# Moving source-side block counts into the first aggregation pass, and the ranking masks onto ScalarE

A Trainium2 kernel in raw Bass, reviewed for correctness before it was run.

## The reference

~~~python
import numpy as np
import jax
import jax.numpy as jnp
def _softmax(x, axis=-1):
    return jax.nn.softmax(x, axis=axis)
def _gelu(x):
    return jax.nn.gelu(x, approximate=True)
def _silu(x):
    return jax.nn.silu(x)
def _sigmoid(x):
    return jax.nn.sigmoid(x)
def _layernorm(x, axis=-1, eps=1e-05):
    m = jnp.mean(x, axis=axis, keepdims=True)
    v = jnp.var(x, axis=axis, keepdims=True)
    return (x - m) / jnp.sqrt(v + eps)
def _scatter_add(tgt, idx, src, axis=0):
    return tgt.at[idx].add(src)
def _segment_sum(src, seg, n):
    return jax.ops.segment_sum(src, seg, n)
kernel_name = 'mk_gnn_resnorm_d2_gnn_r8_f81ab7'
def setup_inputs(seed: int=0):
    np.random.seed(seed)
    _w = jnp.asarray
    def _rec_inputs():
        import jax
        import jax.numpy as jnp
        _gk = jax.random.key(seed)
        x = -6.415e-05 + 1 * jax.random.normal(jax.random.fold_in(_gk, 1), (6250, 256), jnp.float32)
        _s = jax.random.randint(jax.random.fold_in(_gk, 2), (50000,), 0, 6250, jnp.int32)
        _d = jax.random.randint(jax.random.fold_in(_gk, 3), (50000,), 0, 6250, jnp.int32)
        _loop = jnp.arange(6250, dtype=jnp.int32)
        src = jnp.concatenate([_s, _d, _loop])
        dst = jnp.concatenate([_d, _s, _loop])
        _o = jnp.argsort(dst, stable=True)
        src = src[_o]
        dst = dst[_o]
        edge_weight = jax.random.uniform(jax.random.fold_in(_gk, 13), (106250,), jnp.float32, 0.0, 0.999998)
        edge_weight_n2 = jax.random.uniform(jax.random.fold_in(_gk, 14), (106250,), jnp.float32, 0.0, 0.999998)
        return (x, src, dst, edge_weight, edge_weight_n2)
    x, src, dst, edge_weight, edge_weight_n2 = _rec_inputs()
    def _L0_gnn_setup():
        import jax, jax.numpy as jnp
        import numpy as np
        EPS = 1e-05
        def layer_norm(x, w, b):
            mu = jnp.mean(x, axis=-1, keepdims=True)
            d = x - mu
            var = jnp.mean(d * d, axis=-1, keepdims=True)
            return d * jax.lax.rsqrt(var + EPS) * w + b
        key = jax.random.key(seed)
        ks = jax.random.split(key, 16)
        N, E, D, B = (5000, 40000, 256, 64)
        s = 1.0 / np.sqrt(D)
        inp = {'node': jax.random.normal(ks[0], (N, D), dtype=jnp.float32), 'edge_index': jax.random.randint(ks[1], (2, E), 0, N, dtype=jnp.int32), 'edge_attr': jax.random.uniform(ks[2], (E,), dtype=jnp.float32), 'batch_ptr': jnp.sort(jax.random.randint(ks[3], (B + 1,), 0, N, dtype=jnp.int32)), 'W_rel': jax.random.normal(ks[4], (D, D), dtype=jnp.float32) * s, 'b_rel': jnp.zeros((D,), dtype=jnp.float32), 'W_root': jax.random.normal(ks[5], (D, D), dtype=jnp.float32) * s, 'ln1_w': jnp.ones((D,), dtype=jnp.float32), 'ln1_b': jnp.zeros((D,), dtype=jnp.float32), 'W1': jax.random.normal(ks[6], (D, D), dtype=jnp.float32) * s, 'b1': jnp.zeros((D,), dtype=jnp.float32), 'ln2_w': jnp.ones((D,), dtype=jnp.float32), 'ln2_b': jnp.zeros((D,), dtype=jnp.float32), 'W2': jax.random.normal(ks[7], (D, D), dtype=jnp.float32) * s, 'b2': jnp.zeros((D,), dtype=jnp.float32)}
        return inp
    _L0_gnn_all = _L0_gnn_setup()
    _L0_gnn_in = {k: v for k, v in _L0_gnn_all.items() if k in ('batch_ptr', 'W_rel', 'b_rel', 'W_root', 'ln1_w', 'ln1_b', 'W1', 'b1', 'ln2_w', 'ln2_b', 'W2', 'b2')}
    del _L0_gnn_all
    def _L1_gnn_setup():
        import jax, jax.numpy as jnp
        import numpy as np
        N_NODES = 12500
        N_EDGES = 100000
        DIM = 256
        EPS = 1e-05
        key = jax.random.key(seed)
        ks = jax.random.split(key, 12)
        H = DIM
        s = 1.0 / np.sqrt(H)
        s2 = 1.0 / np.sqrt(2 * H)
        return {'feat': jax.random.normal(ks[0], (N_NODES, DIM), dtype=jnp.float32), 'src': jax.random.randint(ks[1], (N_EDGES,), 0, N_NODES, dtype=jnp.int32), 'dst': jax.random.randint(ks[2], (N_EDGES,), 0, N_NODES, dtype=jnp.int32), 'iw': jax.random.uniform(ks[3], (N_EDGES,), dtype=jnp.float32), 'ow': jax.random.uniform(ks[4], (N_EDGES,), dtype=jnp.float32), 'gamma': jnp.ones((DIM,), jnp.float32), 'beta': jnp.zeros((DIM,), jnp.float32), 'W_in': jax.random.uniform(ks[5], (H, H), jnp.float32, -s, s), 'b_in': jax.random.uniform(ks[6], (H,), jnp.float32, -s, s), 'W_out': jax.random.uniform(ks[7], (H, H), jnp.float32, -s, s), 'b_out': jax.random.uniform(ks[8], (H,), jnp.float32, -s, s), 'W_x2i': jax.random.uniform(ks[9], (2 * H, 2 * H), jnp.float32, -s2, s2), 'b_x2i': jax.random.uniform(ks[10], (2 * H,), jnp.float32, -s2, s2), 'W_h2h': jax.random.uniform(ks[11], (H, 2 * H), jnp.float32, -s, s)}
    _L1_gnn_all = _L1_gnn_setup()
    _L1_gnn_in = {k: v for k, v in _L1_gnn_all.items() if k in ('gamma', 'beta', 'W_in', 'b_in', 'W_out', 'b_out', 'W_x2i', 'b_x2i', 'W_h2h')}
    del _L1_gnn_all
    return {'x': x, 'src': src, 'dst': dst, 'edge_weight': edge_weight, 'edge_weight_n2': edge_weight_n2, 'L0_gnn_batch_ptr': _L0_gnn_in['batch_ptr'], 'L0_gnn_W_rel': _L0_gnn_in['W_rel'], 'L0_gnn_b_rel': _L0_gnn_in['b_rel'], 'L0_gnn_W_root': _L0_gnn_in['W_root'], 'L0_gnn_ln1_w': _L0_gnn_in['ln1_w'], 'L0_gnn_ln1_b': _L0_gnn_in['ln1_b'], 'L0_gnn_W1': _L0_gnn_in['W1'], 'L0_gnn_b1': _L0_gnn_in['b1'], 'L0_gnn_ln2_w': _L0_gnn_in['ln2_w'], 'L0_gnn_ln2_b': _L0_gnn_in['ln2_b'], 'L0_gnn_W2': _L0_gnn_in['W2'], 'L0_gnn_b2': _L0_gnn_in['b2'], 'L1_gnn_gamma': _L1_gnn_in['gamma'], 'L1_gnn_beta': _L1_gnn_in['beta'], 'L1_gnn_W_in': _L1_gnn_in['W_in'], 'L1_gnn_b_in': _L1_gnn_in['b_in'], 'L1_gnn_W_out': _L1_gnn_in['W_out'], 'L1_gnn_b_out': _L1_gnn_in['b_out'], 'L1_gnn_W_x2i': _L1_gnn_in['W_x2i'], 'L1_gnn_b_x2i': _L1_gnn_in['b_x2i'], 'L1_gnn_W_h2h': _L1_gnn_in['W_h2h']}
def reference(x, src, dst, edge_weight, edge_weight_n2, L0_gnn_batch_ptr, L0_gnn_W_rel, L0_gnn_b_rel, L0_gnn_W_root, L0_gnn_ln1_w, L0_gnn_ln1_b, L0_gnn_W1, L0_gnn_b1, L0_gnn_ln2_w, L0_gnn_ln2_b, L0_gnn_W2, L0_gnn_b2, L1_gnn_gamma, L1_gnn_beta, L1_gnn_W_in, L1_gnn_b_in, L1_gnn_W_out, L1_gnn_b_out, L1_gnn_W_x2i, L1_gnn_b_x2i, L1_gnn_W_h2h):
    import jax
    import jax.numpy as jnp
    def _L0_gnn_ref(node, edge_index, edge_attr, batch_ptr, W_rel, b_rel, W_root, ln1_w, ln1_b, W1, b1, ln2_w, ln2_b, W2, b2):
        import jax, jax.numpy as jnp
        import numpy as np
        EPS = 1e-05
        def layer_norm(x, w, b):
            mu = jnp.mean(x, axis=-1, keepdims=True)
            d = x - mu
            var = jnp.mean(d * d, axis=-1, keepdims=True)
            return d * jax.lax.rsqrt(var + EPS) * w + b
        N = node.shape[0]
        src, dst = (edge_index[0], edge_index[1])
        msg = node[src] * edge_attr[:, None]
        agg = jax.ops.segment_sum(msg, dst, num_segments=N)
        cnt = jax.ops.segment_sum(jnp.ones_like(edge_attr), dst, num_segments=N)
        agg = agg / jnp.maximum(cnt, 1.0)[:, None]
        h = agg @ W_rel.T + b_rel + node @ W_root.T
        h = jax.nn.relu(layer_norm(h @ W1.T + b1, ln1_w, ln1_b))
        h = jax.nn.relu(layer_norm(h @ W2.T + b2, ln2_w, ln2_b))
        return h
    def _L1_gnn_ref(feat, src, dst, iw, ow, gamma, beta, W_in, b_in, W_out, b_out, W_x2i, b_x2i, W_h2h):
        import jax, jax.numpy as jnp
        import numpy as np
        N_NODES = 12500
        N_EDGES = 100000
        DIM = 256
        EPS = 1e-05
        N = feat.shape[0]
        num_steps = 1
        mean = jnp.mean(feat, axis=0)
        var = jnp.var(feat, axis=0)
        h = (feat - mean) * jax.lax.rsqrt(var + EPS) * gamma + beta
        for _ in range(num_steps):
            feat_in = h @ W_in + b_in
            feat_out = h @ W_out + b_out
            a_in = jax.ops.segment_sum(feat_in[src] * iw[:, None], dst, num_segments=N)
            a_out = jax.ops.segment_sum(feat_out[dst] * ow[:, None], src, num_segments=N)
            a = jnp.concatenate((a_in, a_out), axis=1)
            xi = a @ W_x2i + b_x2i
            hh = h @ W_h2h
            i_i, i_n = jnp.split(xi, 2, axis=1)
            h_i, h_n = jnp.split(hh, 2, axis=1)
            input_gate = jax.nn.sigmoid(i_i + h_i)
            new_gate = jnp.tanh(i_n + h_n)
            h = new_gate + input_gate * (h - new_gate)
        return h
    edge_index = jnp.stack([src, dst])
    x = _layernorm(x + _L0_gnn_ref(x, edge_index, edge_weight, L0_gnn_batch_ptr, L0_gnn_W_rel, L0_gnn_b_rel, L0_gnn_W_root, L0_gnn_ln1_w, L0_gnn_ln1_b, L0_gnn_W1, L0_gnn_b1, L0_gnn_ln2_w, L0_gnn_ln2_b, L0_gnn_W2, L0_gnn_b2), axis=-1)
    x = _layernorm(x + _L1_gnn_ref(x, src, dst, edge_weight, edge_weight_n2, L1_gnn_gamma, L1_gnn_beta, L1_gnn_W_in, L1_gnn_b_in, L1_gnn_W_out, L1_gnn_b_out, L1_gnn_W_x2i, L1_gnn_b_x2i, L1_gnn_W_h2h), axis=-1)
    return x
_drawn_inputs = setup_inputs
def setup_inputs(seed=0):
    import zlib
    import numpy as np
    out = dict(_drawn_inputs(seed))
    spreads = {'L0_gnn_b_rel': (0.0, 0.1),
     'L0_gnn_ln1_w': (1.0, 0.2),
     'L0_gnn_ln1_b': (0.0, 0.1),
     'L0_gnn_b1': (0.0, 0.1),
     'L0_gnn_ln2_w': (1.0, 0.2),
     'L0_gnn_ln2_b': (0.0, 0.1),
     'L0_gnn_b2': (0.0, 0.1),
     'L1_gnn_gamma': (1.0, 0.2),
     'L1_gnn_beta': (0.0, 0.1)}
    factors = {'L1_gnn_b_x2i': 7.408}
    for name, (base, spread) in spreads.items():
        noise = np.random.default_rng([zlib.crc32(name.encode()), seed]).standard_normal(out[name].shape)
        drawn = base * np.exp(spread * noise) if base else spread * noise
        out[name] = jnp.asarray(drawn.astype(out[name].dtype))
    for name, factor in factors.items():
        out[name] = (out[name] * factor).astype(out[name].dtype)
    return out
~~~

## The kernel before

This version passed the check below.

Parts that the change does not touch are left out, as marked.

~~~python
import concourse.bass as bass
from concourse import mybir
from contextlib import ExitStack
F32 = mybir.dt.float32
I32 = mybir.dt.int32
BF16 = mybir.dt.bfloat16
ALU = mybir.AluOpType
ACT = mybir.ActivationFunctionType
AX = mybir.AxisListType
ENG = mybir.EngineType
N = 6250
E = 106250
D = 256
P = 128
EPS = 1e-5
NB = -(-N // P)
NP = NB * P
LAST = N - (NB - 1) * P
UN = 8
NC = -(-E // (P * 2 * UN)) * 2 * UN
NS = -(-(NC + NB - 1) // (2 * UN)) * 2 * UN
IT = NS // (2 * UN)
TJ = -(-(NS + 12) // P)
TW = TJ * P
F = 3
AW = D + 2
KT = D // P
RING = 4
HOTS = 8
LAG = 6
AHEAD = 12
SG = 4
NR = NS + 16
BW = 56
assert BW >= IT >= NB
def build(nc, a, out):
    ctx = ExitStack()
    with ctx:
        def sb(name, shape, dt=F32):
            return ctx.enter_context(nc.sbuf_tensor(name, shape, dt))
        sems = []
        def sem(name):
            s = ctx.enter_context(nc.semaphore(name))
            sems.append(s)
            return s
        y_dram = nc.dram_tensor("y_nodes", (NP, D), F32, kind="Internal").ap()
        part_dram = nc.dram_tensor("gate_parts", (NP, 2 * D), F32, kind="Internal").ap()
        list_dram = {k: nc.dram_tensor(f"{k}_list", (P * NS, F), I32, kind="Internal").ap() for k in ("dst", "src")}
# ... lines 49 to 142 left out
        ps = [ctx.enter_context(nc.psum_tensor(f"ps{k}", [P, 512], F32)) for k in range(8)]
# ... lines 144 to 175 left out
        C_MSG, C_MM, C_ADD = 2 * UN, RING, RING
# ... lines 177 to 211 left out
        def tile_loads_r(sp, t, h):
            sp.wait_ge(d["o_stats"], t - 1)
            sp.dma_start(xs[:, h, :], a["x"][bass.ds(t * P, P), :]).then_inc(d[f"xs_loaded{h}"], 16)
            sp.dma_start(xT[:, h, :].rearrange("p (t n) -> p t n", t=KT),
                         a["xT"][:, :, bass.ds(t * P, P)]).then_inc(d[f"xs_loaded{h}"], 16)
        def y_store(sp, t, h):
            sp.wait_ge(d["y_ready"], t + 1)
            sp.dma_start(y_dram[bass.ds(t * P, P), :], yo[:, h, :]).then_inc(d[f"y_stored{h}"], 16)
        def p_load(sp, t):
            sp.dma_start(p_y, y_dram[bass.ds(t * P, P), :]).then_inc(d["p_y_loaded"], 16)
        def p_store(sp, t):
            sp.wait_ge(d["p_out_ready"], t + 2)
            sp.dma_start(part_dram[bass.ds(t * P, P), :], p_out).then_inc(d["p_out_stored"], 16)
            sp.wait_ge(d["p_out_stored"], 16 * t + 16)
            sp.sem_inc(d["p_out_free"], 1)
        def f_load(sp, t, q):
            sp.dma_start(yt[:, q, :], y_dram[bass.ds(t * P, P), :]).then_inc(d[f"f_loaded{q}"], 16)
            sp.dma_start(part[:, q, :], part_dram[bass.ds(t * P, P), :]).then_inc(d[f"f_loaded{q}"], 16)
        def out_store(sp, t, h):
            sp.wait_ge(d["f_out"], t + 1)
            sp.dma_start(out[bass.ds(t * P, P), :], fo[:, h, :]).then_inc(d[f"out_stored{h}"], 16)
        @block.sync
        def _(sp):
# ... lines 235 to 252 left out
            y_store(sp, NB - 1, 0)
            sp.wait_ge(s_exp, 2 * IT)
            reload_list(sp, "src")
            sp.wait_ge(d["y_stored0"], 16 * ((NB + 1) // 2))
# ... lines 257 to 281 left out
        def scatter_pool(pool, k):
# ... lines 283 to 285 left out
            def body(i):
                for h in range(2):
                    c = 2 * UN * i + UN * h
                    ge_(pool, s_sct[k][h], 16 * UN * i)
                    nc.gpsimd.tensor_copy(sc_s[:, h, :, :], src[:, bass.ds(c, UN), :]).then_inc(s_stg[k], 1)
                    nc.gpsimd.tensor_copy(pos_s[:, h, :], pos_i[:, bass.ds(c, UN)]).then_inc(s_stg[k], 1)
                    wait_apart(pool, s_stg[k], 4 * i + 2 * h + 2)
                    for j in range(UN):
                        nc.gpsimd.indirect_dma_start(
                            out=list_dram[k], out_offset=bass.IndirectOffsetOnAxis(ap=pos_s[:, h, j:j + 1], axis=0),
                            in_=sc_s[:, h, j, :], in_offset=None).then_inc(s_sct[k][h], 16)
            body(0)
            with pool.Fori(1, NC // (2 * UN)) as i:
# ... lines 299 to 313 left out
        def _(pool):
# ... lines 315 to 340 left out
            uns = pool.value_load(flag_i[0:1, 0:1], min_val=0, max_val=1)
            with pool.If(uns > 0):
                scatter_pool(pool, "dst")
            gather_pool(pool, a["x"], 0)
# ... lines 345 to 349 left out
            gather_pool(pool, y_dram, 2)
            def h_tile(t, q):
                pool.wait_ge(d[f"f_loaded{q}"], 8 * (t - q) + 32)
                nc.gpsimd.tensor_tensor(hh[:, q, :], yt[:, q, :], st_row[:, 0, :], ALU.mult).then_inc(s_hm, 1)
                pool.wait_ge(s_hm, t + 1)
                nc.gpsimd.tensor_tensor(hh[:, q, :], hh[:, q, :], st_row[:, 1, :], ALU.add).then_inc(d["h_ready"], 1)
            def rstd(t, h):
                pool.wait_ge(d["f_stats"], t + 3)
                nc.gpsimd.tensor_tensor(rsd[:, 4 + h:5 + h], mv[:, h, 1:2], epsc[:, :], ALU.add).then_inc(s_ve, 1)
                pool.wait_ge(s_ve, t + 1)
                nc.gpsimd.tensor_tensor(rsd[:, 6 + h:7 + h], rsd[:, 4 + h:5 + h], mhalf[:, :], ALU.pow).then_inc(d["f_rstd"], 1)
            pool.wait_ge(d["bn_rows_copied"], 1)
            h_tile(0, 0)
            h_tile(1, 1)
            def four(i):
                for u in range(4):
                    t = 4 * i + u
                    if not isinstance(t, int) or t + 2 < NB:
                        h_tile(t + 2, (u + 2) % 4)
                    rstd(t, u % 2)
            with pool.Fori(0, (NB - 1) // 4 - 1) as i:
                four(i)
            four((NB - 1) // 4 - 1)
            rstd(NB - 1, 0)
        def scale_act(act, phase, first=0, end=IT, extra=None):
            with act.Fori(first, end) as i:
                for s in range(2 * UN):
                    t = 2 * UN * i + s
                    act.wait_ge(s_gat[s], 16 * (IT * phase) + 16 * i + 16)
                    act.wait_ge(s_mm, phase * NS + t + 1)
                    nc.scalar.activation(msg[:, s % RING, 0:D + 1], g_row[:, s, :], ACT.Copy,
                                         scale=rec_s[:, s // UN, s % UN, 2:3].bitcast(F32)).then_inc(s_msg, 1)
                    if extra is not None:
                        extra(i, s)
        @block.scalar
        def _(act):
            raw_loads = [
                (wrel, a["W_rel"].rearrange("(t p) n -> p t n", p=P)),
                (wroot, a["W_root"].rearrange("(t p) n -> p t n", p=P)),
                (w1T, a["W1T"].rearrange("(t p) n -> p t n", p=P)),
                (w2T[:, :, :], a["W2T"].rearrange("(t p) n -> p t n", p=P)),
                (winT, a["W_inT"].rearrange("(t p) n -> p t n", p=P)),
                (woutT, a["W_outT"].rearrange("(t p) n -> p t n", p=P)),
                (wx, a["W_x2i"].rearrange("(t p) n -> p t n", p=P)),
                (wh[:, :, :], a["W_h2h"].rearrange("(t p) n -> p t n", p=P)),
                (brl[:, :], a["b_rel"]), (bio[:, 0, :], a["b_in"]), (bio[:, 1, :], a["b_out"]),
                (gb[:, 0, :], a["gamma"]), (gb[:, 1, :], a["beta"]), (bx[0:1, :], a["b_x2i"]),
                (b1r, a["b1"])]
            for k, n in enumerate(("ln1_w", "ln1_b", "ln2_w", "ln2_b", "b2")):
                raw_loads.append((rows[:, k, :], a[n].broadcast_to((P, D))))
            for t, v in raw_loads:
                act.dma_start(t, v).then_inc(s_wt, 16)
            def signs(first, end):
                with act.Fori(first, end) as b:
                    nc.scalar.activation(sign_o, blk["src"], ACT.Sign, bias=half_b[:, bass.ds(b, 1)],
                                         accum_out=sgn[:, bass.ds(b, 1)]).then_inc(s_sgn, 1)
                    act.wait_ge(s_sgn, b + 1)
            act.wait_ge(s_blk, 1)
            signs(0, 9)
            act.wait_ge(s_cst, 1)
            act.wait_ge(s_one, 1)
            act.wait_ge(s_wt, 16 * 20)
            nc.scalar.copy(sel3[:, 0, :, 0], bio[:, 0, :])
            nc.scalar.copy(sel3[:, 1, :, 1], bio[:, 1, :])
            for k in range(KT):
                ins = nc.scalar.activation(brb[:, k, :], ones[:, :], ACT.Copy, scale=brl[:, k:k + 1])
            ins.then_inc(s_fwc, 1)
            fused = [wP[:, :, :].rearrange("p t n -> p (t n)"), wQ[:, :, :].rearrange("p t n -> p (t n)"), cb[:, :],
                     b1w[:, 0, :], b1w[:, 1, :], b2w[:, 0, :], b2w[:, 1, :], r3[:, :]]
            for n, o in enumerate(fused):
                act.wait_ge(s_fw, n + 1)
                nc.scalar.copy(o, ps[4 + n % 2][0:o.shape[0], 0:o.shape[1]]).then_inc(s_fwc, 1)
            signs(9, NB)
            scale_act(act, 0)
            def a_tile(t, h):
                act.wait_ge(d["rc_ready"], t + 1)
                act.wait_ge(d["agg_transposed"], t + 1)
                nc.scalar.activation(aggS[:, h, :], acc_a[:, bass.ds(t * AW, D)], ACT.Copy,
                                     scale=rsd[:, h:h + 1]).then_inc(d["agg_scaled"], 1)
                act.wait_ge(d["agg_transposed"], t + 3)
                act.wait_ge(d["z1_ready"], t + 1)
                nc.scalar.copy(aggT[:, h, :], ps[0][:, 0:D]).then_inc(d["aggT_copied"], 1)
                act.wait_ge(d["z1_stats"], t + 1)
                nc.scalar.activation(rsd[:, 2 + h:3 + h], mv[:, h, 1:2], ACT.Sqrt, bias=epsc[:, 0:1]).then_inc(d["z1_std"], 1)
            def b_tile(t, h):
                act.wait_ge(d["z1_norm"], t + 1)
                nc.scalar.activation(u1[:, h, :], u1[:, h, :], ACT.Relu).then_inc(d["r1_relu"], 1)
                act.wait_ge(d["r1_transposed"], t + 1)
                act.wait_ge(d["z2_ready"], t + 1)
                nc.scalar.copy(rT[:, h, :], ps[2][:, 0:D]).then_inc(d["rT_copied"], 1)
                act.wait_ge(d["z2_stats"], t + 1)
                nc.scalar.activation(rsd[:, 4 + h:5 + h], mv[:, 2 + h, 1:2], ACT.Sqrt, bias=epsc[:, 0:1]).then_inc(d["z2_std"], 1)
                act.wait_ge(d["o_stats"], t + 1)
                nc.scalar.activation(rsd[:, 6 + h:7 + h], mv[:, 4 + h, 1:2], ACT.Sqrt, bias=epsc[:, 0:1]).then_inc(d["o_std"], 1)
            a_tile(0, 0)
            def pair(i):
                for h in (1, 0):
                    a_tile(2 * i + (2 - h), h)
# ... lines 448 to 450 left out
            act.wait_ge(d["bn_stats_ready"], 1)
            nc.scalar.activation(rsd[:, 8:8 + KT], fst[:, :, 1], ACT.Sqrt, bias=epsc[:, 0:1]).then_inc(d["bn_std"], 1)
            act.wait_ge(s_gdt, 1)
            scale_act(act, 1)
            def p_act(t, s):
                if s == 1:
                    act.wait_ge(s_rec, NS + AHEAD + NS // SG + 3)
                    act.wait_ge(s_add, C_ADD + 2 * NS)
                    act.wait_ge(d["p_transposed"], t + 1)
                    nc.scalar.copy(p_s1, acc_a[:, bass.ds(t * AW, D)]).then_inc(d["p_s1_staged"], 1)
                if s == 6:
                    act.wait_ge(d["p_transposed"], t + 2)
                    act.wait_ge(d["p_product"], t + 1)
                    nc.scalar.copy(p_yT, ps[4][:, 0:D])
                    nc.scalar.copy(p_s1T, ps[4][:, D:2 * D]).then_inc(d["p_copied"], 1)
                if s == 15:
                    act.wait_ge(d["p_product"], t + 2)
                    act.wait_ge(d["p_out_free"], t + 1)
                    nc.scalar.copy(p_out, ps[5][:, :]).then_inc(d["p_out_ready"], 1)
            scale_act(act, 2, 0, NB, p_act)
            scale_act(act, 2, NB, IT)
            def s_tile(t, h):
                ge_(act, d["f_transposed"], t - 1)
                nc.scalar.copy(s2S[:, h, :], acc_b[:, bass.ds(t * AW, D)]).then_inc(d["s2_staged"], 1)
            def c_tile(t, h):
                act.wait_ge(d["f_transposed"], t + 1)
# ... lines 477 to 498 left out
            g_tile(NB - 1, 0)
        def steps_pe(pe, phase, first=0, end=IT, extra=None):
            with pe.Fori(first, end) as i:
                for s in range(2 * UN):
                    t = 2 * UN * i + s
# ... lines 504 to 506 left out
                    nc.tensor.matmul(ps[s % RING][:, 0:AW], oneh[:, s % HOTS, :], msg[:, s % RING, :],
                                     start=True, stop=True).then_inc(s_mm, 1)
                    if extra is not None:
                        extra(i, s)
        @block.tensor
        def _(pe):
            pe.wait_ge(s_cst, 1)
            def totals(n):
                pe.wait_ge(s_cnt, n + 1)
                nc.tensor.matmul(ps[6][:, 0:BW], ones[:, :], cnt[:, :], start=True, stop=True)
                nc.tensor.matmul(ps[6][:, 64:64 + BW], ltri[:, :], cnt[:, :], start=True, stop=True).then_inc(s_tot, 1)
                if n == 0:
                    pe.wait_ge(s_flt, 1)
                    nc.tensor.matmul(ps[6][:, 128:129], ones[:, :], bad[:, :], start=True, stop=True).then_inc(s_tot, 1)
                pe.wait_ge(s_tr, n + 1)
                for j in range(TJ):
                    last = nc.tensor.matmul(ps[6 + j // 4][:, j % 4 * P:(j % 4 + 1) * P],
                                            stp[:, TJ + j:TJ + j + 1].broadcast_to((P, P)), ident[:, :], start=True, stop=True)
                for j in range(TJ if n == 0 else 0):
                    last = nc.tensor.matmul(ps[2 + j // 4][0:1, j % 4 * P:(j % 4 + 1) * P], stp[:, j:j + 1], ident[:, :],
                                            start=True, stop=True)
                last.then_inc(s_trd, 1)
            pe.wait_ge(s_wt, 16 * 20)
            pe.wait_ge(s_fwc, 1)
            for q, lhs in enumerate((wrel, wroot)):
                for m in range(KT):
                    for k in range(KT):
                        last = nc.tensor.matmul(ps[4 + q][:, m * D:(m + 1) * D], lhs[:, k, m * P:(m + 1) * P], w1T[:, k, :],
                                                start=(k == 0), stop=(k == KT - 1))
                last.then_inc(s_fw, 1)
            pe.wait_ge(s_fwc, 2)
            for k in range(KT):
                nc.tensor.matmul(ps[4][:, 0:D], brb[:, k, :], w1T[:, k, :], start=(k == 0), stop=False)
            nc.tensor.matmul(ps[4][:, 0:D], ones[0:1, :], b1r, start=False, stop=True).then_inc(s_fw, 1)
            for n in range(2 * KT):
                q, m = n // KT, n % KT
                pe.wait_ge(s_fwc, 3 + n)
                for k in range(KT):
                    last = nc.tensor.matmul(ps[4 + (n + 1) % 2][:, :], (winT, woutT)[q][:, k, m * P:(m + 1) * P], wx[:, q * KT + k, :],
                                            start=(k == 0), stop=(k == KT - 1))
                last.then_inc(s_fw, 1)
            pe.wait_ge(s_fwc, 3 + 2 * KT)
            for q in range(2):
                for k in range(KT):
                    nc.tensor.matmul(ps[4 + (2 * KT + 1) % 2][0:3, :], sel3[:, q, k, :], wx[:, q * KT + k, :], start=(q == 0 and k == 0), stop=False)
            nc.tensor.matmul(ps[4 + (2 * KT + 1) % 2][0:3, :], one3[0:1, :], bx[0:1, :], start=False, stop=True).then_inc(s_fw, 1)
            totals(0)
            steps_pe(pe, 0, 0, 1)
            totals(1)
            steps_pe(pe, 0, 1, IT)
            def a_tile(t, h):
                pe.wait_ge(d["agg_scaled"], t + 1)
                pe.wait_ge(d["aggT_copied"], t + 1)
                for k in range(KT):
                    last = nc.tensor.transpose(ps[0][:, k * P:(k + 1) * P], aggS[:, h, k * P:(k + 1) * P], ident[:, :])
                last.then_inc(d["agg_transposed"], 1)
                pe.wait_ge(d[f"xs_loaded{h}"], 16 * t + (16 if h else 32))
                pe.wait_ge(d["aggT_copied"], t + 2)
                pe.wait_ge(d["z1_stats"], t)
                for k in range(KT):
                    nc.tensor.matmul(ps[1][:, 0:D], xT[:, h, k * P:(k + 1) * P], wQ[:, k, :], start=(k == 0), stop=False)
                for k in range(KT):
                    last = nc.tensor.matmul(ps[1][:, 0:D], aggT[:, h, k * P:(k + 1) * P], wP[:, k, :], start=False, stop=(k == KT - 1))
                last.then_inc(d["z1_ready"], 1)
            def b_tile(t, h):
                pe.wait_ge(d["r1_relu"], t + 1)
                pe.wait_ge(d["rT_copied"], t)
                for k in range(KT):
                    last = nc.tensor.transpose(ps[2][:, k * P:(k + 1) * P], u1[:, h, k * P:(k + 1) * P], ident[:, :])
                last.then_inc(d["r1_transposed"], 1)
                pe.wait_ge(d["rT_copied"], t + 1)
                pe.wait_ge(d["z2_stats"], t)
                for k in range(KT):
                    last = nc.tensor.matmul(ps[3][:, 0:D], rT[:, h, k * P:(k + 1) * P], w2T[:, k, :], start=(k == 0), stop=(k == KT - 1))
# ... lines 581 to 594 left out
            for q in range(2):
                for k in range(KT):
                    last = nc.tensor.matmul(ps[5][:, q * D + k * P:q * D + (k + 1) * P], spread[q][:, k, :], ident[:, :],
                                            start=True, stop=True)
            n = 0
            for q, wt in enumerate((b1w, b2w, wh)):
# ... lines 601 to 604 left out
            pe.wait_ge(s_gdt, 1)
            steps_pe(pe, 1)
            def p_pe(t, s):
                if s == 4:
                    pe.wait_ge(d["p_y_loaded"], 16 * t + 16)
                    pe.wait_ge(d["p_s1_staged"], t + 1)
                    pe.wait_ge(d["p_copied"], t + 1)
                    for q, v in enumerate((p_y, p_s1)):
                        for k in range(KT):
# ... lines 614 to 616 left out
                for n, (lhs, wt, k) in enumerate([(l, w, k) for l, w in ((p_yT, wh), (p_s1T, b1w)) for k in range(KT)]):
                    if s == 8 + n:
                        if n == 0:
                            pe.wait_ge(d["p_copied"], t + 2)
                            pe.wait_ge(d["p_out_ready"], t + 1)
                        last = nc.tensor.matmul(ps[5][:, :], lhs[:, k * P:(k + 1) * P], wt[:, k, :],
                                                start=(n == 0), stop=(n == 2 * KT - 1))
                        if n == 2 * KT - 1:
                            last.then_inc(d["p_product"], 1)
            steps_pe(pe, 2, 0, NB, p_pe)
            steps_pe(pe, 2, NB, IT)
            def c_tile(t, h):
                ge_(pe, d["f_copied_act"], t - 1)
# ... lines 630 to 635 left out
            def m_tile(t, h, q):
                pe.wait_ge(d[f"f_loaded{q}"], 8 * (t - q) + 32)
                pe.wait_ge(d["gates_ready"], t + 1)
                nc.tensor.matmul(ps[2 + h][:, :], ident[:, :], part[:, q, :], start=True, stop=False)
                pe.wait_ge(d["f_copied_act"], t + 1)
                pe.wait_ge(d["f_copied_dve"], t + 1)
                for k in range(KT):
                    nc.tensor.matmul(ps[2 + h][:, :], s2T[:, h, k * P:(k + 1) * P], b2w[:, k, :], start=False, stop=False)
                nc.tensor.matmul(ps[2 + h][:, :], r3T[:, h, :], r3[:, :], start=False, stop=True).then_inc(d["f_product"], 1)
            c_tile(0, 0)
            def four(i):
# ... lines 647 to 649 left out
            four(0)
            with pe.Fori(1, (NB - 1) // 4) as i:
                four(i)
            m_tile(NB - 1, 0, (NB - 1) % 4)
        @block.vector
        def _(dve):
            v = nc.vector
            chain = [0, 0]
            def link(ins, apart=False):
                chain[0] += 1
                ins.then_inc(s_dve, 1)
                if apart:
                    wait_apart(dve, s_dve, chain[1] + chain[0])
                else:
                    dve.wait_ge(s_dve, chain[1] + chain[0])
            class looped:
                def __init__(self, n, per):
                    self.n, self.per = n, per
                def start(self, i):
                    self.at = chain[0]
                    chain[1] = i * self.per
                def end(self):
                    assert chain[0] - self.at == self.per, (chain[0] - self.at)
                    chain[0] = self.at + self.n * self.per
                    chain[1] = 0
            for s, c in ((s_msg, C_MSG), (s_mm, C_MM), (s_add, C_ADD), (d["agg_transposed"], 2),
                         (d["z1_ready"], 2), (d["z2_ready"], 2), (d["aggT_copied"], 1), (d["f_stats"], 2),
                         (d["f_product"], 2), (d["gates_ready"], 2), (d["p_transposed"], 1), (d["p_product"], 1),
                         (d["p_out_free"], 1), (d["p_out_ready"], 1), (d["p_copied"], 1)):
                dve.sem_inc(s, c)
            dve.wait_ge(s_cst, 1)
            v.tensor_copy(node_f[:, :], node_i[:, :])
            v.tensor_copy(blk_f[:, :], blk_i[:, :])
            v.tensor_copy(t_f[:, :], t_i[:, :])
            v.memset(cnt[:, :], 0.0)
            v.memset(sgn[:, :], 0.0)
            v.memset(off["dst"][:, :], 0.0)
            v.memset(off["src"][:, :], 0.0)
            v.memset(stp[:, :], 0.0)
            v.memset(tw[:, :, :], 0.0)
            link(v.memset(rank_p, 0.0))
            v.memset(one3[0:1, 2:3], 1.0).then_inc(s_one, 1)
            link(v.tensor_scalar(half_b[:, :], blk_f[:, :], -1.0, 0.5, ALU.mult, ALU.add))
            link(v.tensor_scalar(one_b[:, :], blk_f[:, :], -1.0, None, ALU.mult))
            def records(k, key_i, row_i, wt):
                r = lists()[k][0]
                link(v.tensor_copy(r[:, 0:NC, 0], row_i))
                if k == "dst":
                    link(v.tensor_copy(r[:, 0:NC, 1].bitcast(F32), key_i))
                else:
                    link(v.tensor_single_scalar(shr, key_i, P - 1, ALU.bitwise_and))
                    link(v.tensor_copy(r[:, 0:NC, 1].bitcast(F32), shr))
                link(v.tensor_copy(r[:, 0:NC, 2].bitcast(F32), wt))
            def counts(k, first, n):
                for u in range(n):
                    link(v.tensor_scalar(hits, blk[k], blk_f[:, bass.ds(first + u, 1)], None, ALU.is_equal, ALU.add,
                                         accum_out=cnt[:, bass.ds(first + u, 1)]))
            def blocks_of(k, key_i):
                link(v.tensor_single_scalar(shr, key_i, 7, ALU.arith_shift_right))
                link(v.tensor_copy(blk[k], shr))
            def shifted(o, x):
                link(v.tensor_copy(twi[:, :], x))
                link(v.tensor_single_scalar(twi[:, :], twi[:, :], 7, ALU.arith_shift_right))
                link(v.tensor_copy(o, twi[:, :]))
            def step_tables(k, n):
                T = lambda q: tw[:, q, :]
                tot, nsA, ns, inc, first, D_, E_, fc, lc, tmp = (T(q) for q in range(10))
                link(v.tensor_copy(tot, ps[6][:, 0:BW]))
                link(v.tensor_scalar(tmp, tot, 127.0, None, ALU.add))
                shifted(nsA, tmp)
                if k == "dst":
                    link(v.tensor_tensor_scan(E_, tot, tot, 0.0, ALU.add, ALU.max))
                    link(v.tensor_tensor(tmp, E_, tot, ALU.subtract))
                    shifted(fc, tmp)
                    link(v.tensor_scalar(tmp, E_, 1.0, None, ALU.subtract))
                    shifted(lc, tmp)
                    link(v.tensor_tensor(ns, lc, fc, ALU.subtract))
                    link(v.tensor_scalar(tmp, tot, 1.0, None, ALU.min))
                    link(v.scalar_tensor_tensor(ns, ns, 1.0, tmp, ALU.add, ALU.mult))
                    link(v.tensor_tensor(tmp, nsA, ns, ALU.subtract))
                    link(v.scalar_tensor_tensor(ns, tmp, flag[:, 0:1], ns, ALU.mult, ALU.add))
                else:
                    link(v.tensor_copy(ns, nsA))
                link(v.tensor_tensor_scan(inc, ns, ns, 0.0, ALU.add, ALU.max))
                link(v.tensor_tensor(first, inc, ns, ALU.subtract))
                link(v.scalar_tensor_tensor(off[k][:, 0:BW], first, float(P), ps[6][:, 64:64 + BW], ALU.mult, ALU.add))
                gt = ge[:, :, :]
                link(v.tensor_tensor(gt, t_f[:, :].unsqueeze(2).broadcast_to((P, TJ, NB - 1)),
# ... lines 738 to 760 left out
                link(v.memset(bad[:, :], 0.0))
            def rank_block(k, b):
                link(v.tensor_scalar(mask, blk[k], blk_f[:, bass.ds(b, 1)], None, ALU.is_equal))
                link(v.tensor_tensor_scan(scan, mask, mask, off[k][:, bass.ds(b, 1)], ALU.add, ALU.max), True)
# ... lines 765 to 778 left out
            CU = 7
# ... lines 780 to 815 left out
            def sum_steps(k, acc, phase, ranges):
# ... lines 817 to 821 left out
                def stage_one(chunk, slot):
                    v.tensor_copy(rec_s[:, slot // UN, slot % UN, :],
                                  rec_a[:, bass.ds(chunk, 1), :].rearrange("p o f -> p (o f)")).then_inc(s_rec, 1)
                def stage_some(t, slot):
                    src = rec_b if k == "dst" else rec_a
                    v.tensor_copy(rec_s[:, slot // UN, slot % UN:slot % UN + SG, :], src[:, bass.ds(t, SG), :]).then_inc(s_rec, 1)
                def hot(t, slot):
                    node = rec_s[:, slot // UN, slot % UN, 1:2].bitcast(F32)
                    o = oneh[:, slot % HOTS, :]
                    if k == "dst":
                        v.tensor_scalar(o, node_f[:, :], step_n[:, bass.ds(t, 1)], node, ALU.add, ALU.is_equal).then_inc(s_oh, 1)
                    else:
                        v.tensor_scalar(o, node_f[:, :], node, None, ALU.is_equal).then_inc(s_oh, 1)
                if phase == 0:
                    dve.wait_ge(s_dead, 32)
# ... lines 837 to 846 left out
                def body(i):
                    for h in range(2):
# ... lines 849 to 852 left out
                        for j in range(UN):
                            t = UN * g + j
                            s = UN * h + j
                            if phase == 0 and j == 0:
                                dve.wait_ge(s_rec, t + UN)
                                v.tensor_copy(rec_b[:, bass.ds(t, UN), :], rec_s[:, h, :, :]).then_inc(s_exp, 1)
                            dve.wait_ge(s_mm, phase * NS + t + LAG - HOTS + 1 + RING)
                            if phase == 0:
                                dve.wait_ge(s_rec, t + LAG + 1)
                            else:
                                dve.wait_ge(s_rec, staged + 4 * i + (s + LAG) // SG + 1)
                            hot(t + LAG, (s + LAG) % (2 * UN))
                            if phase == 0:
                                if j == UN - (AHEAD - UN):
                                    dve.wait_ge(s_exp, g + 1)
                                stage_one(chunks[j], (s + AHEAD) % (2 * UN))
                            elif (s + LAG) % SG == 0:
                                stage_some(t + LAG + SG, (s + LAG + SG) % (2 * UN))
                            dve.wait_ge(s_add, phase * NS + t + RING)
                            dve.wait_ge(s_mm, phase * NS + t + RING + 1)
                            o = acc[:, bass.ds(blocks[j] * AW, AW)]
                            v.tensor_tensor(o, o, ps[s % RING][:, 0:AW], ALU.add).then_inc(s_add, 1)
                for first, end, extra, per, after in ranges:
                    lp = looped(end - first, per)
                    with dve.Fori(first, end) as i:
                        lp.start(i - first if first else i)
                        body(i)
                        if extra is not None:
                            extra(i)
                        lp.end()
                    if after is not None:
                        after()
            def src_tables():
                dve.wait_ge(s_sgn, NB)
                link(v.tensor_scalar(sgn[:, 0:NB], sgn[:, 0:NB], float(NC), 0.5, ALU.add, ALU.mult))
                link(v.tensor_tensor(cnt[:, 0:NB], sgn[:, 0:NB], sgn[:, 1:NB + 1], ALU.subtract))
                dve.sem_inc(s_cnt, 1)
                dve.wait_ge(s_tot, 3)
                step_tables("src", 1)
            def src_records():
                dve.wait_ge(s_in["w2"], 16)
                records("src", src_i, dst_i, w2_f)
            dve.wait_ge(s_az, 2)
            sum_steps("dst", acc_a, 0, (
                (0, 1, None, 0, src_tables),
                (1, NB + 1, lambda i: rank_block("src", i - 1), 3, src_records),
                (NB + 1, IT, None, 0, None)))
            positions("src")
            def norm(o, z, q, w, b, rs):
                link(v.reciprocal(rsd[:, rs:rs + 1], rsd[:, rs:rs + 1]))
                link(v.scalar_tensor_tensor(z, z, mv[:, q, 0:1], w, ALU.subtract, ALU.mult))
                return v.scalar_tensor_tensor(o, z, rsd[:, rs:rs + 1], b, ALU.mult, ALU.add)
            def count_tile(t, h):
                ge_(dve, d["agg_scaled"], t)
                link(v.tensor_scalar(rsd[:, h:h + 1], acc_a[:, bass.ds(t * AW + D + 1, 1)], 1.0, None, ALU.max))
                v.reciprocal(rsd[:, h:h + 1], rsd[:, h:h + 1]).then_inc(d["rc_ready"], 1)
            def a_tile(t, h):
                count_tile(t, h)
                dve.wait_ge(d["z1_ready"], t + 3)
                link(v.tensor_tensor(zs1, ps[1][:, 0:D], cb[:, :], ALU.add))
                link(v.bn_stats(st6[:, h, :], zs1), True)
                v.bn_aggr(mv[:, h, :], st6[:, h, :]).then_inc(d["z1_stats"], 1)
                dve.wait_ge(d["z1_std"], t + 1)
                ge_(dve, d["r1_transposed"], t - 1)
                norm(u1[:, h, :], zs1, h, rows[:, 0, :], rows[:, 1, :], 2 + h).then_inc(d["z1_norm"], 1)
            def b_tile(t, h):
                dve.wait_ge(d["z2_ready"], t + 3)
                link(v.tensor_tensor(zs2, ps[3][:, 0:D], rows[:, 4, :], ALU.add))
                link(v.bn_stats(st6[:, 2 + h, :], zs2), True)
                v.bn_aggr(mv[:, 2 + h, :], st6[:, 2 + h, :]).then_inc(d["z2_stats"], 1)
                dve.wait_ge(d["z2_std"], t + 1)
                link(norm(zs2, zs2, 2 + h, rows[:, 2, :], rows[:, 3, :], 4 + h))
                link(v.scalar_tensor_tensor(zs2, zs2, 0.0, xs[:, h, :], ALU.max, ALU.add))
                link(v.bn_stats(st6[:, 4 + h, :], zs2), True)
                v.bn_aggr(mv[:, 4 + h, :], st6[:, 4 + h, :]).then_inc(d["o_stats"], 1)
                dve.wait_ge(d["o_std"], t + 1)
# ... lines 929 to 931 left out
            def y_stats(t, last):
                dve.wait_ge(d["y_transposed"], t + 1)
                m = LAST if last else P
                for k in range(KT):
                    ins = v.bn_stats(stats[:, k, bass.ds(t, 1), :].rearrange("p o c -> p (o c)"), ps[4][:, k * P:k * P + m])
                ins.then_inc(d["y_statted"], 1)
            PER = 2 * (1 + 2 + 2 + 2 + 3 + 1 + 1 + 1)
# ... lines 939 to 945 left out
            lp = looped((NB - 1) // 2 - 1, PER)
            with dve.Fori(1, (NB - 1) // 2) as i:
                lp.start(i - 1)
                pair(i)
                lp.end()
            b_tile(NB - 1, 0)
            y_stats(NB - 1, True)
            dve.wait_ge(d["y_statted"], NB)
            for k in range(KT):
# ... lines 955 to 988 left out
            def s_tile(t, h):
                ge_(dve, d["f_transposed"], t - 1)
                v.tensor_copy(rs3s[:, h, :], rs3[:, bass.ds(t, 1), :].rearrange("p o c -> p (o c)")).then_inc(d["rs3_staged"], 1)
            def c_tile(t, h):
                dve.wait_ge(d["f_transposed"], t + 1)
# ... lines 994 to 1033 left out
def kernel(**inputs):
# ... lines 1035 to 1063 left out
    ins = {k: nc.dram_tensor(k, v.shape, mybir.dt.from_np(v.dtype), kind="ExternalInput").ap() for k, v in arrays.items()}
    out = nc.dram_tensor("out", (N, D), F32, kind="ExternalOutput").ap()
# ... lines 1066 to 1069 left out
~~~

## The change

The change takes source-side sorting work off the serial prologue and off VectorE. ScalarE computes the first 32 Sign-and-accumulate block counts before the first aggregation pass. The remaining counts are spread at four per trip over that pass's first five trips. Over the next 49 trips ScalarE builds each block's equality mask as Relu(1 - |blk - b|), so VectorE only runs the scan and the predicated copy. PE computes the source totals after five trips instead of one, and the DVE ranges shift to match.

~~~diff
--- before.py
+++ after.py
@@ -370,8 +370,11 @@
             with pool.Fori(0, (NB - 1) // 4 - 1) as i:
                 four(i)
             four((NB - 1) // 4 - 1)
             rstd(NB - 1, 0)
+        SIGNS = 32
+        SIGN_IT = 5
+        SIGN_PER = -(-(NB - SIGNS) // SIGN_IT)
         def scale_act(act, phase, first=0, end=IT, extra=None):
             with act.Fori(first, end) as i:
                 for s in range(2 * UN):
                     t = 2 * UN * i + s
@@ -399,14 +402,14 @@
                 raw_loads.append((rows[:, k, :], a[n].broadcast_to((P, D))))
             for t, v in raw_loads:
                 act.dma_start(t, v).then_inc(s_wt, 16)
             def signs(first, end):
-                with act.Fori(first, end) as b:
-                    nc.scalar.activation(sign_o, blk["src"], ACT.Sign, bias=half_b[:, bass.ds(b, 1)],
-                                         accum_out=sgn[:, bass.ds(b, 1)]).then_inc(s_sgn, 1)
-                    act.wait_ge(s_sgn, b + 1)
-            act.wait_ge(s_blk, 1)
-            signs(0, 9)
+                for b in range(first, end):
+                    sign(b)
+            def sign(b):
+                nc.scalar.activation(sign_o, blk["src"], ACT.Sign, bias=half_b[:, bass.ds(b, 1)],
+                                     accum_out=sgn[:, bass.ds(b, 1)]).then_inc(s_sgn, 1)
+                act.wait_ge(s_sgn, b + 1)
             act.wait_ge(s_cst, 1)
             act.wait_ge(s_one, 1)
             act.wait_ge(s_wt, 16 * 20)
             nc.scalar.copy(sel3[:, 0, :, 0], bio[:, 0, :])
@@ -418,10 +421,23 @@
                      b1w[:, 0, :], b1w[:, 1, :], b2w[:, 0, :], b2w[:, 1, :], r3[:, :]]
             for n, o in enumerate(fused):
                 act.wait_ge(s_fw, n + 1)
                 nc.scalar.copy(o, ps[4 + n % 2][0:o.shape[0], 0:o.shape[1]]).then_inc(s_fwc, 1)
-            signs(9, NB)
-            scale_act(act, 0)
+            act.wait_ge(s_blk, 1)
+            signs(0, SIGNS)
+            def sign_act(i, s):
+                if s % 4 == 1 and s // 4 < SIGN_PER:
+                    sign(SIGNS + SIGN_PER * i + s // 4)
+            def mask_act(i, s):
+                if s == 3:
+                    act.wait_ge(s_rnk, i - SIGN_IT + 1)
+                    nc.scalar.activation(mask, blk["src"], ACT.Abs, bias=one_b[:, bass.ds(i - SIGN_IT, 1)]).then_inc(s_mska, 1)
+                if s == 7:
+                    act.wait_ge(s_mska, i - SIGN_IT + 1)
+                    nc.scalar.activation(mask, mask, ACT.Relu, scale=-1.0, bias=1.0).then_inc(s_msk, 1)
+            scale_act(act, 0, 0, SIGN_IT, sign_act)
+            scale_act(act, 0, SIGN_IT, SIGN_IT + NB, mask_act)
+            scale_act(act, 0, SIGN_IT + NB, IT)
             def a_tile(t, h):
                 act.wait_ge(d["rc_ready"], t + 1)
                 act.wait_ge(d["agg_transposed"], t + 1)
                 nc.scalar.activation(aggS[:, h, :], acc_a[:, bass.ds(t * AW, D)], ACT.Copy,
@@ -550,11 +566,11 @@
                 for k in range(KT):
                     nc.tensor.matmul(ps[4 + (2 * KT + 1) % 2][0:3, :], sel3[:, q, k, :], wx[:, q * KT + k, :], start=(q == 0 and k == 0), stop=False)
             nc.tensor.matmul(ps[4 + (2 * KT + 1) % 2][0:3, :], one3[0:1, :], bx[0:1, :], start=False, stop=True).then_inc(s_fw, 1)
             totals(0)
-            steps_pe(pe, 0, 0, 1)
+            steps_pe(pe, 0, 0, SIGN_IT)
             totals(1)
-            steps_pe(pe, 0, 1, IT)
+            steps_pe(pe, 0, SIGN_IT, IT)
             def a_tile(t, h):
                 pe.wait_ge(d["agg_scaled"], t + 1)
                 pe.wait_ge(d["aggT_copied"], t + 1)
                 for k in range(KT):
@@ -674,9 +690,9 @@
                     chain[1] = 0
             for s, c in ((s_msg, C_MSG), (s_mm, C_MM), (s_add, C_ADD), (d["agg_transposed"], 2),
                          (d["z1_ready"], 2), (d["z2_ready"], 2), (d["aggT_copied"], 1), (d["f_stats"], 2),
                          (d["f_product"], 2), (d["gates_ready"], 2), (d["p_transposed"], 1), (d["p_product"], 1),
-                         (d["p_out_free"], 1), (d["p_out_ready"], 1), (d["p_copied"], 1)):
+                         (s_rnk, 1), (d["p_out_free"], 1), (d["p_out_ready"], 1), (d["p_copied"], 1)):
                 dve.sem_inc(s, c)
             dve.wait_ge(s_cst, 1)
             v.tensor_copy(node_f[:, :], node_i[:, :])
             v.tensor_copy(blk_f[:, :], blk_i[:, :])
@@ -882,22 +898,28 @@
                         lp.end()
                     if after is not None:
                         after()
             def src_tables():
-                dve.wait_ge(s_sgn, NB)
+                dve.wait_ge(s_sgn, SIGNS + SIGN_PER * SIGN_IT)
                 link(v.tensor_scalar(sgn[:, 0:NB], sgn[:, 0:NB], float(NC), 0.5, ALU.add, ALU.mult))
                 link(v.tensor_tensor(cnt[:, 0:NB], sgn[:, 0:NB], sgn[:, 1:NB + 1], ALU.subtract))
                 dve.sem_inc(s_cnt, 1)
                 dve.wait_ge(s_tot, 3)
                 step_tables("src", 1)
+            def rank_src(i):
+                b = i - SIGN_IT
+                dve.wait_ge(s_msk, b + 1)
+                wait_apart(dve, s_rnk, b + 1)
+                link(v.tensor_tensor_scan(scan, mask, mask, off["src"][:, bass.ds(b, 1)], ALU.add, ALU.max), True)
+                v.copy_predicated(rank_p, mask.bitcast(I32), scan).then_inc(s_rnk, 1)
             def src_records():
                 dve.wait_ge(s_in["w2"], 16)
                 records("src", src_i, dst_i, w2_f)
             dve.wait_ge(s_az, 2)
             sum_steps("dst", acc_a, 0, (
-                (0, 1, None, 0, src_tables),
-                (1, NB + 1, lambda i: rank_block("src", i - 1), 3, src_records),
-                (NB + 1, IT, None, 0, None)))
+                (0, SIGN_IT, None, 0, src_tables),
+                (SIGN_IT, SIGN_IT + NB, rank_src, 1, src_records),
+                (SIGN_IT + NB, IT, None, 0, None)))
             positions("src")
             def norm(o, z, q, w, b, rs):
                 link(v.reciprocal(rsd[:, rs:rs + 1], rsd[:, rs:rs + 1]))
                 link(v.scalar_tensor_tensor(z, z, mv[:, q, 0:1], w, ALU.subtract, ALU.mult))
~~~

## The check

The check is the build for the chip, then a run in the instruction-level simulator with its race detector on. The run must end, and the outputs must be finite and agree with the reference within bounds. The ways it can end:

A. it passes
B. a data race: two accesses to the same memory (SBUF, PSUM or DRAM) that nothing orders, a PSUM bank conflict among them
C. a semaphore race: a wait that different increments can meet, or an increment or clear that is not ordered with a wait and can change what the wait sees
D. deadlock or hang: instructions wait on each other for ever, whether the build finds the cycle, the simulator stops, or the run times out
E. NaN or inf turns up in an output or on the way
F. wrong values: finite, but they differ from the reference by more than the check allows
G. a read of memory that was never written or still holds another tile's data, or an access out of bounds
H. the build refuses the kernel: no space, an operand or instruction that the hardware rules do not allow, or a check of the builder such as low-precision accumulation
I. the chip stops the program with an error

## The review, before the run

Constants: `NB`=49, `NC`=832, `NS`=880, `IT`=55, `BW`=56. `SIGN_PER` = ceil(17/5) = 4, so the loop issues 32 + 4·5 = 52 signs, for b = 0..51. There are only 49 blocks.

**`sgn`, the least trusted place.** DVE zeroes it with `v.memset(sgn[:, :], 0.0)`, ScalarE fills one column per `sign(b)`, and `src_tables` reads it.
- The reader waits for 52, so the order is sound. The contents are not.
- `tensor_scalar(sgn[:, 0:NB], ..., float(NC), 0.5, ...)` turns columns 0..48 into counts of entries with blk >= b.
- The next line subtracts `sgn[:, 1:NB + 1]`, which includes column 49. The old code never wrote that column, so it stayed at the memset zero, the right count beyond the last block.
- Now trip i=4, s=5 runs `sign(49)`. Every blk is below 48.5, so column 49 becomes about -832. It lies outside the `0:NB` rescale and stays raw.
- `cnt[:, 48]` is therefore too large by 832 on every partition. Extra writes to columns 50 and 51 are not read here.

**Consequence.**
- `totals(1)` feeds this to the `ones` and `ltri` matmuls. Through `ps[6][:, 64:64 + BW]`, if `ltri` is the exclusive prefix, `off["src"][p, 48]` gains 832·p.
- `first[48]` stays correct, since only the last block's `ns` is inflated. It is near 840 steps, or about 107,000 ranks.
- Partition 127 adds 105,664, giving about 213,000. `list_dram["src"]` has 128·880 = 112,640 rows.
- Source indices are random, so nearly every partition holds block-48 entries.
- If `positions` uses the rank directly, most of those entries leave the tensor. If it uses lane·880 + step, steps reach about 1,660. Lane 127 then leaves the tensor, roughly a dozen entries, while the others overwrite rows of the next lane.
- The scatter passes `pos_s` to `indirect_dma_start` with no bounds argument. An out-of-bounds row is the likely first report. If the simulator tolerates it, or hidden code clamps, the source aggregation is wrong. Colliding rows from scatters in flight could also be reported as a race.

**`mask` handoff: safe.**
- `s_rnk` starts at 1. ScalarE waits for i-4 before Abs, and DVE's `copy_predicated` increments once per trip.
- Relu waits `s_mska` and increments `s_msk`. DVE waits `s_msk` >= b+1 before the scan.
- Earlier destination-side uses of `mask` precede the one-hots and gathers that ScalarE already waited on.

**`scan` and `rank_p`: safe.** `wait_apart(dve, s_rnk, b + 1)` protects `scan` from the previous copy. Later linked DVE operations order the final `rank_p` write before `positions`.

**Progress: safe.**
- ScalarE at trip i, s=3 needs the DVE ranking of trip i-1. That ranking needs messages through 16i-1 and the mask made at trip i-1, s=7. Both are already issued, so there is no cycle.
- PE leaves step 79 and waits for `s_cnt`. DVE reaches `src_tables` after adding step 79, and ScalarE has issued the 52nd sign at i=4, s=13.

**Loop coverage and chain: safe.** The ranges 0..5, 5..54 and 54..55 cover all 55 trips on DVE and ScalarE. PE splits at 5. `rank_src` has one `link`, matching `per`=1.

**PSUM: safe.** `totals(1)` uses banks 6 and 7. Accumulation uses banks 0 to 3.

**Indices: safe for on-chip tiles.** Dynamic columns reach 51. The tables appear to be `BW`=56 wide, so sign writes stay inside `sgn` even though column 49 is semantically wrong.

**Numerics of the mask: safe.** Block differences are small integers, so Abs and Relu give exactly 0 or 1, and the I32 bitcast is nonzero only for a match.

**Residual doubt.** The declarations of `s_msk`, `s_mska` and `s_rnk` are not shown. `one_b` already being computed suggests they exist. `sign_o` lives longer now, so hidden aliasing is a small race risk.

Chances: A 2%, B 9%, C 1%, D 2%, E 2%, F 25%, G 54%, H 4%, I 1%.

Forecast: G.

## The result

The version failed with a data race.

~~~text
RaceCondition: Single-core race (core 0)
WRITE(src_list) without proper synchronization with prior op WRITE(src_list) that updates src_scattered0 to 192, but this WRITE only waited on src_scattered0 >= 128. Both are SDMA packets (numbered per (queue, engine) ring, over the whole run, in the order their producers registered them): prior is packet #899 on SWDGE queue 0 (qPoolDynamic) engine 0; current is packet #904 on SWDGE queue 0 (qPoolDynamic) engine 11: different SDMA engines of one queue, and nothing but a waited semaphore orders packets across engines. Remedy: wait the earlier DMA's semaphore before issuing the later one, or kee [cut]
Prior Instruction I-751 :  PL DMACopy out=[dt.int32@src_list_set:[[3, 112640], [1, 3]]] in=[dt.int32@sc_s_set+9:[[48, 128], [1, 3]], dt.int32@pos_s_set+3:[[16, 128], [1, 1]], R[Pool_last_index_749]] queue=qPoolDynamic mode=Copy oob_is_err=True cce_op=AluOpType.bypass single_packet=False ant_dge_precooked=False  update:S[src_scattered0]+=16
Current Instruction I-789 :  PL DMACopy out=[dt.int32@src_list_set:[[3, 112640], [1, 3]]] in=[dt.int32@sc_s_set+24:[[48, 128], [1, 3]], dt.int32@pos_s_set+8:[[16, 128], [1, 1]], R[Pool_last_index_787]] queue=qPoolDynamic mode=Copy oob_is_err=True cce_op=AluOpType.bypass single_packet=False ant_dge_precooked=False  update:S[src_scattered1]+=16
~~~

## The repair

A later version passed the same check. Against the failing version:

~~~diff
--- before.py
+++ after.py
@@ -894,37 +894,38 @@
                         lp.start(i - first if first else i)
                         body(i)
                         if extra is not None:
                             extra(i)
                         lp.end()
                     if after is not None:
                         after()
             def src_tables():
                 dve.wait_ge(s_sgn, SIGNS + SIGN_PER * SIGN_IT)
-                link(v.tensor_scalar(sgn[:, 0:NB], sgn[:, 0:NB], float(NC), 0.5, ALU.add, ALU.mult))
+                link(v.tensor_scalar(sgn[:, 0:NB + 1], sgn[:, 0:NB + 1], float(NC), 0.5, ALU.add, ALU.mult))
                 link(v.tensor_tensor(cnt[:, 0:NB], sgn[:, 0:NB], sgn[:, 1:NB + 1], ALU.subtract))
                 dve.sem_inc(s_cnt, 1)
                 dve.wait_ge(s_tot, 3)
                 step_tables("src", 1)
             def rank_src(i):
                 b = i - SIGN_IT
                 dve.wait_ge(s_msk, b + 1)
                 wait_apart(dve, s_rnk, b + 1)
                 link(v.tensor_tensor_scan(scan, mask, mask, off["src"][:, bass.ds(b, 1)], ALU.add, ALU.max), True)
                 v.copy_predicated(rank_p, mask.bitcast(I32), scan).then_inc(s_rnk, 1)
             def src_records():
                 dve.wait_ge(s_in["w2"], 16)
                 records("src", src_i, dst_i, w2_f)
             dve.wait_ge(s_az, 2)
             sum_steps("dst", acc_a, 0, (
                 (0, SIGN_IT, None, 0, src_tables),
                 (SIGN_IT, SIGN_IT + NB, rank_src, 1, src_records),
                 (SIGN_IT + NB, IT, None, 0, None)))
+            dve.wait_ge(s_rnk, NB + 1)
             positions("src")
             def norm(o, z, q, w, b, rs):
                 link(v.reciprocal(rsd[:, rs:rs + 1], rsd[:, rs:rs + 1]))
                 link(v.scalar_tensor_tensor(z, z, mv[:, q, 0:1], w, ALU.subtract, ALU.mult))
                 return v.scalar_tensor_tensor(o, z, rsd[:, rs:rs + 1], b, ALU.mult, ALU.add)
             def count_tile(t, h):
                 ge_(dve, d["agg_scaled"], t)
                 link(v.tensor_scalar(rsd[:, h:h + 1], acc_a[:, bass.ds(t * AW + D + 1, 1)], 1.0, None, ALU.max))
                 v.reciprocal(rsd[:, h:h + 1], rsd[:, h:h + 1]).then_inc(d["rc_ready"], 1)
~~~

## Which parts matter

Each of these was run through the same check:

- only the part of the repair at lines 903 to 903 (from `link(v.tensor_scalar(sgn[:, 0:NB], sgn[:, 0:NB], float(NC), 0.5, ALU.a`) of the failing version: passed the check
- only the part of the repair at lines 922 to 922 (from `positions("src")`) of the failing version: failed with a data race, as before

## Why

**The lines.** `SIGN_PER = -(-(NB - SIGNS) // SIGN_IT)` is ceil(17/5) = 4, so ScalarE issues 32 + 4·5 = 52 signs, for b = 0 to 51. There are `NB` = 49 blocks. At i = 4, s = 5, `sign(SIGNS + SIGN_PER * i + s // 4)` is `sign(49)`, which writes column 49 of `sgn`. The old code stopped at `signs(9, NB)` and left that column at the zero from `v.memset(sgn[:, :], 0.0)`.

A raw column holds (entries with blk >= b) minus (entries below) over `NC` = 832 entries. No node number reaches block 49, so column 49 becomes -832, unless a padding key set in the lines left out reaches it. `src_tables` rescales only `sgn[:, 0:NB]`, but subtracts `sgn[:, 1:NB + 1]`. So `cnt[:, 48]` comes out 832 too large on every partition.

**From counts to the message.** `cnt` feeds `totals(1)`, and `off["src"]` takes `ps[6][:, 64:64 + BW]`. If `ltri` is an exclusive prefix over partitions, the block-48 offset of partition p is 832·p too high. `rank_src` starts its scan from that offset, and `positions("src")` turns the ranks into scatter rows.

Correct ranks give every entry a row of its own. The scatters rely on that: before each half, `ge_(pool, s_sct[k][h], 16 * UN * i)` waits only for earlier trips of the same half.

The message fits this. `update:S[src_scattered0]+=16` reaching 192 is the twelfth scatter of half 0. Eight belong to `body(0)`, so it is i = 1, j = 3, which agrees with `sc_s_set+9` and `pos_s_set+3`. The later one, `sc_s_set+24` and `pos_s_set+8`, is h = 1, j = 0. The wait of 128 is 16·8·1, from half 0 of i = 1. Nothing before the later scatter waits for 192. With inflated ranks, a row of one scatter can fall on a row of the other, and the two writes of `src_list` are unordered.

**The repair.** Line 903 alone passes the check. It rescales `sgn[:, 0:NB + 1]`, so column 49 becomes (-832 + 832)·0.5 = 0, the value the old code had there. This cures the fault: the counts are right and the rows are distinct again, while the scatter waits stay as they were. The tool's remedy, waiting for the earlier DMA, would order the two writes but leave the wrong rows (not run). Stopping the signs at `NB`, with the wait of 52 in `src_tables` lowered to `NB`, should also do (not run).

`dve.wait_ge(s_rnk, NB + 1)` before `positions("src")` has nothing to do with this failure. Alone it fails as before, and line 903 passes without it.

**Not settled.** `positions` and `ltri` are left out, so the exact colliding rows cannot be computed. The scatter carries `oob_is_err=True`, yet the race was reported at i = 1. A direct rank-to-row map would have sent most block-48 rows past 112,640, probably in the first trip. A map by lane and step, which mostly spills into neighbouring lanes' rows, fits better. Whether some later row would also have left the tensor is unknown.

## On a chip

It would do harm on a chip: source records of block 48 land in other entries' rows, so the source list, and with it the source aggregation, would be wrong whichever write wins. The wrong counts rest on the code, and the row collision on the code with the tool message. That nothing orders DMA writes across SDMA engines except a waited completion semaphore is stated in the Trainium skill, "DMA: Bandwidth & Descriptors", so the surviving record could also vary.

## The review in hindsight

The review named the cause exactly: 52 signs for 49 blocks, column 49 at about -832 and outside the `0:NB` rescale, `cnt[:, 48]` too large by 832. It then chose G with 54% and gave B 9%, although it wrote that "Colliding rows from scatters in flight could also be reported as a race".

The step that went wrong is "An out-of-bounds row is the likely first report". It follows readily under the direct rank-to-row map, but the review had no grounds for preferring that map. Under its own second map only "roughly a dozen entries" leave the tensor. The last block has 6250 - 48·128 = 106 nodes, hence about 1,800 edges, nearly all misplaced inside the list.

Which report comes first then depends on how many scatters are unordered, and that was not counted. `ge_(pool, s_sct[k][h], 16 * UN * i)` waits only for the same half's earlier trips, so the first scatter of half 1 runs against eight unwaited scatters of half 0, or 1,024 rows. That made B a strong rival.

Its finding that the `rank_p` handoff was safe agrees with the runs: the added `s_rnk` wait is not needed to pass.

## What to carry to other kernels

When a loop's trip count is rounded up to an even split, list the indices it now reaches past the real end, and look for any reader that relied on the first untouched slot keeping its initial value. Where a slice and the same slice shifted by one are combined, check that both went through the same rescaling. Scatters kept in flight together are safe only while their rows are distinct, so a wrong count upstream can surface as a write-write race, and a wait added there need not be the cure.
